# A change to a kernel

A Trainium2 kernel in Tile for eight cores. Each change is traced through the code before it is run; then its result is given, and at the end why.

## The inputs

The reference program's inputs, by name, type and shape, before any split over the cores:

~~~text
x: bfloat16 [4, 384, 64, 64]
L0_conv_ln_w: bfloat16 [384]
L0_conv_ln_b: bfloat16 [384]
L0_conv_in_proj_w: bfloat16 [1536, 384]
L0_conv_conv_w: bfloat16 [768, 1, 4]
L0_conv_conv_b: bfloat16 [768]
L0_conv_x_proj_w: bfloat16 [56, 768]
L0_conv_dt_w: bfloat16 [768, 24]
L0_conv_dt_b: bfloat16 [768]
L0_conv_A_log: bfloat16 [768, 16]
L0_conv_D: bfloat16 [768]
L0_conv_out_proj_w: bfloat16 [384, 768]
L1_conv_w_qkv: bfloat16 [1152, 384]
L1_conv_b_qkv: bfloat16 [1152]
L1_conv_w_proj: bfloat16 [384, 384]
L1_conv_b_proj: bfloat16 [384]
L1_conv_rel_bias: bfloat16 [12, 7, 7]
~~~

## The kernel

This version passes the check below. Parts that the changes do not touch are left out, as marked.

~~~python
from concourse import mybir
import concourse.bass as bass
from concourse.kernels.custom_comms.operand import DstId, remote_transfer
from concourse.libnrt import (
    TRN2_NUM_CORES_PER_NODE as NODE,
    PhysicalAddress,
    get_dma_mask_from_physical,
    logical_to_physical_core_id,
)
from concourse.masks import make_identity
BF = mybir.dt.bfloat16
F32 = mybir.dt.float32
ALU = mybir.AluOpType
AF = mybir.ActivationFunctionType
AX = mybir.AxisListType
T = 512
NCH = 8
# ... lines 18 to 38 left out
def kernel(tc, ins, outs):
    nc = tc.nc
    out = outs[0]
    V, S, G, PE = nc.vector, nc.scalar, nc.gpsimd, nc.tensor
    pid = nc.partition_id()
    half = pid % 2
    RG = [list(range(8))]
# ... lines 46 to 48 left out
    def gather(buf, cuts):
        dst = buf[:, 1:8]
        with tc.collective(replica_groups=RG, shared_outs=[dst], sems=len(cuts) + 1) as c:
            passed = c.remote_sem_update_broadcast(c.sems[len(cuts)]).ins
            for arm in tc.SwitchCoreId([mybir.EngineType.Pool], n=arms):
# ... lines 54 to 67 left out
    def swap(dst, src):
        with tc.collective(replica_groups=RG, shared_outs=[dst], sems=2) as c:
            passed = c.remote_sem_update_broadcast(c.sems[1]).ins
            n = 0
            for arm in tc.SwitchCoreId([mybir.EngineType.Pool], n=arms):
# ... lines 73 to 84 left out
    cc_dram = [nc.dram_tensor(f"cc_dram{k}", [16, T], BF) for k in range(NCH)]
    dg_dram = [[nc.dram_tensor(f"dg_dram{k}_{q}", [128, 4, 4, 128], BF) for q in range(4)] for k in range(2)]
    bias_dram = [nc.dram_tensor(f"bias_dram{q}", [64, 12 * ks], BF) for q, ks in enumerate((14 * 14, 10 * 22))]
    v_dram = nc.dram_tensor("v_dram", [2660, 12 * 33], BF)
    with tc.sbuf_pool(name="const", bufs=1) as cp, tc.sbuf_pool(name="big", bufs=1) as bigp:
        ident = cp.tile([128, 128], BF, name="ident")
        make_identity(nc, ident[:])
# ... lines 92 to 95 left out
        R = bigp.tile([128, 3, 70, 64], BF, name="R")
        xp = bigp.tile([128, 3, 38, 70], BF, name="xp")
        XE = 27
        bm = [bigp.tile([128, 12, ks], BF, name=f"bm{q}") for q, ks in enumerate((196, 220))]
        def x_rows(r0, r1):
            for c in range(3):
                V.tensor_copy(xp[:, c, r0:r1, 3:67], R[:, c, bass.ds(half * 32 + r0, r1 - r0), :])
            for c in range(3):
                G.tensor_copy(xp[:, c, r0:r1, 0:3], xp[:, c, r0:r1, 3:4].to_broadcast([128, r1 - r0, 3]))
                G.tensor_copy(xp[:, c, r0:r1, 67:70], xp[:, c, r0:r1, 66:67].to_broadcast([128, r1 - r0, 3]))
        Gs = cp.tile([128, 3, 384], BF, name="Gs")
        wqT = cp.tile([128, 3, 1152], BF, name="wqT")
# ... lines 108 to 121 left out
        so2 = cp.tile([128, 3, 2], F32, name="so2")
        xsum = cp.tile([128, 3, NCH], F32, name="xsum")
        xsq = cp.tile([128, 3, NCH], F32, name="xsq")
# ... lines 125 to 135 left out
        def finish_stats(sp, pp, mean_e2, so):
            hl = sp.tile([128, 3, 2, 2], BF, name="hl")
            V.tensor_scalar(out=hl[:, :, 0, :], in0=mean_e2[:], scalar1=1.0 / 12.0, scalar2=None, op0=ALU.mult)
            V.scalar_tensor_tensor(out=hl[:, :, 1, :], in0=mean_e2[:], scalar=1.0 / 12.0, in1=hl[:, :, 0, :], op0=ALU.mult,
                                   op1=ALU.subtract)
            ps = pp.tile([128, 3, 2, 2], F32, tag="misc", name="gst")
            for m in range(3):
                for k in range(3):
                    PE.matmul(ps[:, m], lhsT=Gs[:, k, m * 128 : (m + 1) * 128], rhs=hl[:, k],
                              start=(k == 0), stop=(k == 2))
            g = sp.tile([128, 3, 2], F32, name="gstat")
            V.tensor_reduce(out=g[:], in_=ps[:].rearrange("p m s q -> p m q s"), axis=AX.X, op=ALU.add)
            v = sp.tile([128, 3], F32, name="gvar")
            V.scalar_tensor_tensor(out=v[:], in0=g[:, :, 0], scalar=-1.0, in1=g[:, :, 0], op0=ALU.mult, op1=ALU.mult)
            V.scalar_tensor_tensor(out=v[:], in0=g[:, :, 1], scalar=EPS, in1=v[:], op0=ALU.add, op1=ALU.add)
            G.tensor_tensor(out=so[:, :, 0], in0=v[:], in1=mhalf[:, 0:3], op=ALU.pow)
            V.scalar_tensor_tensor(out=so[:, :, 1], in0=g[:, :, 0], scalar=-1.0, in1=so[:, :, 0], op0=ALU.mult, op1=ALU.mult)
        with tc.sbuf_pool(name="prep", bufs=1) as wp, tc.psum_pool(name="prepps", bufs=2) as pp:
            wrow = wp.tile([128, 2, 3, 384], BF, name="wrow")
            wsrc = ins["L0_conv_in_proj_w"].rearrange("(j hh t p) c -> hh p j t c", j=2, hh=2, p=128)
            def load_x(ct, hf):
                nc.sync.dma_start(
                    out=R[:, ct, 3 + 32 * hf : 35 + 32 * hf, :],
# ... lines 159 to 191 left out
            def bn(ct, st, q):
                V.bn_stats(out=st[:, q, :], in_=R[:, ct, 3 + q * 8 : 11 + q * 8, :].rearrange("p a b -> p (a b)"))
            def aggr(st, n, dst):
                mv = wp.tile([128, 2], F32, tag="mv", bufs=2, name="mv")
                V.bn_aggr(out=mv[:], in_=st[:, 0:n])
                V.scalar_tensor_tensor(out=dst[:, 1:2], in0=mv[:, 0:1], scalar=mv[:, 0:1], in1=mv[:, 1:2],
                                       op0=ALU.mult, op1=ALU.add)
                V.tensor_copy(dst[:, 0:1], mv[:, 0:1])
            def act_squares(ct, r0, r1, slot):
                jk = wp.tile([128, 2048], BF, tag="jk", bufs=2, name="jk")
                S.activation(out=jk[:, 0 : (r1 - r0) * 64], in_=R[:, ct, 3 + r0 : 3 + r1, :], func=AF.Square,
                             accum_out=acc[:, 1, slot : slot + 1])
            def row_sums(ps, ct, q0, q1, lo, hi):
                for q in range(q0, q1):
                    PE.matmul(ps[:], lhsT=ident[:], rhs=R[:, ct, 3 + q * 8 : 11 + q * 8, :].rearrange("p a b -> p (a b)"),
                              start=(q == lo), stop=(q == hi - 1))
            def reduce_sums(ps, slot):
                jk = wp.tile([128, 2048], BF, tag="jk", bufs=2, name="jk")
                S.activation(out=jk[:, 0:512], in_=ps[:], func=AF.Identity, accum_out=acc[:, 0, slot : slot + 1])
            with tc.manual_schedule(engines={mybir.EngineType.DVE, mybir.EngineType.Activation, mybir.EngineType.Pool, mybir.EngineType.PE}):
                warm0 = wp.tile([128, 1], F32, name="warm0")
                S.activation(out=warm0[:], in_=mhalf[:, 0:1], func=AF.Exp)
# ... lines 214 to 223 left out
                for b in range(4):
                    G.tensor_copy(sel[:, b, :], ident[0:4, b : b + 1].to_broadcast([4, 128]))
# ... lines 226 to 244 left out
                def transposed(hf, copy):
                    for k in range(3):
                        ps = pp.tile([128, 768], BF, tag="tr", name="psT")
                        for i in range(3):
                            PE.transpose(ps[:, i * 128 : (i + 1) * 128], wrow[:, hf, i, k * 128 : (k + 1) * 128], ident[:])
                        copy(out=WTr[:, k, hf * 384 : (hf + 1) * 384], in_=ps[:, 0:384])
                        V.tensor_scalar(out=WT[:, k, hf * 384 : (hf + 1) * 384], in0=WTr[:, k, hf * 384 : (hf + 1) * 384],
                                        scalar1=lnwf[:, k : k + 1], scalar2=None, op0=ALU.mult)
# ... lines 253 to 260 left out
                S.activation(out=cmx[:], in_=pscm[:, 0:384], func=AF.Copy, scale=-1.0 / 384.0)
                for k in range(3):
                    G.tensor_tensor(out=WT[:, k, 0:384], in0=cmx[:], in1=WT[:, k, 0:384], op=ALU.add)
# ... lines 264 to 270 left out
                V.tensor_scalar(out=me2a[:], in0=me2a[:], scalar1=0.625, scalar2=None, op0=ALU.mult)
                V.tensor_tensor(out=acc[:, 1, 0:1], in0=acc[:, 1, 0:1], in1=acc[:, 1, 1:2], op=ALU.add)
                V.tensor_scalar(out=me1[:, 1, :], in0=acc[:, :, 0], scalar1=1.0 / 4096.0, scalar2=None, op0=ALU.mult)
                V.scalar_tensor_tensor(out=me1[:, 2, :], in0=acc[:, :, 2], scalar=1.0 / 4096.0, in1=me2a[:],
                                       op0=ALU.mult, op1=ALU.add)
                finish_stats(wp, pp, me1, so1)
# ... lines 277 to 280 left out
                S.activation(out=An[:], in_=al[:], func=AF.Exp)
                pscm = transposed(1, S.copy)
                V.tensor_scalar(out=cmz, in0=pscm[:, 0:384], scalar1=-1.0 / 384.0, scalar2=None, op0=ALU.mult)
# ... lines 284 to 289 left out
                V.tensor_scalar(out=An[:], in0=An[:], scalar1=-1.0, scalar2=None, op0=ALU.mult)
                ps = pp.tile([128, 768], BF, tag="tr", name="psT2")
                for dt in range(3):
                    PE.transpose(ps[:, dt * 64 : dt * 64 + 56], xprow[:, dt * 128 : (dt + 1) * 128], ident[0:56, 0:56])
# ... lines 294 to 298 left out
                for dt in range(3):
                    PE.transpose(ps[0:24, dt * 128 : (dt + 1) * 128], dtrow[:, dt, :], ident[:])
# ... lines 301 to 304 left out
        NJ = NCH * 48
        with (
# ... lines 307 to 310 left out
            tc.psum_pool(name="psb", bufs=2, reuse_waits="tile") as psbp,
            tc.psum_pool(name="psm", bufs=2, reuse_waits="tile") as psm,
        ):
            st = [dict() for _ in range(NCH)]
            dAs = []
            for m in range(NB):
                t = p1.tile([128, 2, T], BF, name=f"dA{m}")
                G.memset(t[:, :, 0:1], 0.0)
                dAs.append(t)
            sq_v = xpm[:, 5184 : 5184 + 3 * T].rearrange("p (c t) -> p c t", c=3)
            xdx_v = xpm[0:80, 6720 : 6720 + T]
            jk = xpm[:, 7232 : 7232 + T]
            def rows(k):
                return R[:, :, 3 + 8 * k : 11 + 8 * k, :].rearrange("p c a b -> p c (a b)")
            fill = []
            def mps(name, shape=None, dtype=F32):
                shape = shape or [128, T]
                if fill:
                    fill[0] += 1
                    if fill[0] % 2:
                        return psbp.tile(shape, dtype, tag="b", name=name)
                return psm.tile(shape, dtype, tag="m", name=name)
            def f_sq(k, ct):
                if ct == 0:
                    st[k]["sq"] = sq_v
                S.activation(out=st[k]["sq"][:, ct, :], in_=rows(k)[:, ct, :], func=AF.Square, scale=so1[:, ct, 0:1],
                             bias=so1[:, ct, 1:2])
            def f_stat(k):
# ... lines 339 to 341 left out
                for b in range(4):
                    tb = slice(b * 128, (b + 1) * 128)
                    for ct in range(3):
                        PE.matmul(ps[:, b, 0:2], lhsT=rows(k)[:, ct, tb], rhs=shl[:, ct, :], start=(ct == 0), stop=False)
                        PE.matmul(ps[:, b, 0:2], lhsT=ones[:], rhs=ohl[:, ct, :], start=False, stop=(ct == 2))
                    for ct in range(3):
                        PE.matmul(ps[:, b, 2:3], lhsT=d["sq"][:, ct, tb], rhs=ones[:, 0:1], start=(ct == 0), stop=(ct == 2))
            def f_var(k, q):
                d = st[k]
                if q == 0:
                    m = d["lnm"] = p2.tile([128, 4, 3], F32, tag="lnm", name="lnm")
                    V.tensor_scalar(out=m[:], in0=d["ps_stat"][:], scalar1=1.0 / 384.0, scalar2=None, op0=ALU.mult)
                    return
                m = d["lnm"]
                if q == 1:
                    V.tensor_tensor(out=m[:, :, 0], in0=m[:, :, 0], in1=m[:, :, 1], op=ALU.add)
                elif q == 2:
                    v = d["lnv"] = p2.tile([128, 4], F32, tag="lnv", name="lnv")
                    V.scalar_tensor_tensor(out=v[:], in0=m[:, :, 0], scalar=-1.0, in1=m[:, :, 0], op0=ALU.mult, op1=ALU.mult)
                else:
                    v = d["lnv"]
                    V.scalar_tensor_tensor(out=v[:], in0=m[:, :, 2], scalar=EPS, in1=v[:], op0=ALU.add, op1=ALU.add)
# ... lines 364 to 368 left out
            def f_rT(k):
                d = st[k]
                ps = mps("ps_rT", [4, 128], BF)
                PE.transpose(ps[:], d["lnr"][:], ident[:])
                d["ps_rT"] = ps
            def f_rTe(k, copy=None):
                d = st[k]
                r = p2.tile([4, 128], BF, tag="rT", name="rT")
                (copy or S.copy)(out=r[:], in_=d["ps_rT"][:])
# ... lines 378 to 384 left out
            def f_rb(k, copy=None):
                d = st[k]
                rb = p2.tile([128, T], BF, tag="rb", name="rb")
                (copy or S.copy)(out=rb[:], in_=d["ps_rb"][:])
# ... lines 389 to 395 left out
            def f_xr(k):
                d = st[k]
                xr = p2.tile([128, 3, T], BF, tag="xr", name="xr")
                V.tensor_tensor(out=xr[:], in0=rows(k), in1=d["rb"][:].unsqueeze(1).to_broadcast([128, 3, T]), op=ALU.mult)
                d["xr"] = xr
                xb = p2.tile([128, 3, T + 3], BF, tag="xb", name="xb")
# ... lines 402 to 404 left out
                else:
                    G.tensor_copy(xb[:, :, 0:3], st[k - 1]["xb"][:, :, T : T + 3])
# ... lines 407 to 413 left out
            def f_xbv(k, i):
                V.tensor_scalar(out=st[k]["xb"][:, i, 3 : T + 3], in0=st[k].pop(("in", i))[:], scalar1=wbias[:, i : i + 1],
                                scalar2=None, op0=ALU.add)
            def f_zv(k, i):
                d = st[k]
                if i == 0:
                    d["zs"] = p3.tile([128, 3, T], BF, tag="zs", bufs=3, name="zs")
                V.tensor_scalar(out=d["zs"][:, i, :], in0=d.pop(("in", 3 + i))[:], scalar1=wbias[:, 3 + i : 4 + i],
                                scalar2=None, op0=ALU.add)
            def f_zr(k, i):
                d = st[k]
                if i == 0:
                    d["zs"] = p3.tile([128, 3, T], BF, tag="zs", bufs=3, name="zs")
                S.activation(out=d["zs"][:, i, :], in_=d.pop(("in", 3 + i))[:], func=AF.Identity, bias=wbias[:, 3 + i : 4 + i])
            def f_zsv(k):
                zs = st[k]["zs"]
                S.activation(out=zs[:], in_=zs[:], func=AF.Silu)
            def f_xb(k, i):
                S.activation(out=st[k]["xb"][:, i, 3 : T + 3], in_=st[k].pop(("in", i))[:], func=AF.Identity,
                             bias=wbias[:, i : i + 1])
            def yps(m, name):
                return psy.tile([128, T], F32, tag=f"y{m % 2}", name=name)
            cv_turn = {(k + 2, 0): 3 * k for k in range(NCH)}
            cv_turn[1, 2] = 1
            def f_conv(k, i, m0=0, m1=4):
# ... lines 439 to 441 left out
                for kk in range(m0, m1):
                    PE.matmul(ps[:], lhsT=cwd[:, i, kk, :], rhs=st[k]["xb"][:, i, kk : kk + T], start=(kk == 0), stop=(kk == 3))
            def f_xc(k, i):
                d = st[k]
                if i == 0:
                    d["xc"] = p3.tile([128, 3, T], BF, tag="xc", bufs=3, name="xc")
                S.activation(out=d["xc"][:, i, :], in_=d.pop(("cv", i))[:], func=AF.Silu, bias=cb[:, i : i + 1])
# ... lines 449 to 453 left out
            def f_xd(k, copy=None):
                d = st[k]
                xd = p2.tile([80, T], BF, tag="xd", name="xd")
                d["xd"] = xd
                (copy or S.copy)(out=xd[:], in_=d["ps_xd"][0:80, :])
            def f_xsp(k):
                ps = mps("ps_xs")
                st[k]["ps_xs"] = ps
                for q, t in enumerate((st[k]["xd"], st[k]["xdx"])):
                    PE.matmul(ps[0:80, :], lhsT=ident[0:80, 0:80], rhs=t[:], start=(q == 0), stop=(q == 1))
            def f_xse(k):
                xs = p2.tile([80, T], BF, tag="xs", name="xs")
                st[k]["xs"] = xs
                S.copy(out=xs[:], in_=st[k]["ps_xs"][0:80, :])
# ... lines 468 to 470 left out
            def f_xs(k):
                xs = p2.tile([80, T], BF, tag="xs", name="xs")
                st[k]["xs"] = xs
                V.tensor_tensor(out=xs[:], in0=st[k]["xd"][:],
                                in1=st[k]["xdx"], op=ALU.add)
# ... lines 476 to 505 left out
            def f_loadC(k, q):
                Cb = p3.tile([128, 4, T], BF, tag="Cb", bufs=4, name="Cb")
                st[k]["Cb", q] = Cb
                nc.sync.dma_start(out=Cb[:], in_=cc_dram[k][4 * q : 4 * q + 4, :].unsqueeze(0).to_broadcast([128, 4, T]))
            def f_bTp():
                ps = mps("ps_bT", [128, 4, 80], BF)
                for b in range(4):
                    PE.transpose(ps[:, b, :], st[0]["xs"][:, b * 128 : (b + 1) * 128], ident[0:80, 0:80])
                st[0]["bT"] = ps
            def f_bT():
                bT = p1.tile([128, 2, 4], BF, name="bT")
                V.tensor_copy(bT[:], st[0].pop("bT")[:, :, 32:34].rearrange("p b n -> p n b"))
                V.tensor_tensor(out=st[0]["Dg", 0][:, 0:2], in0=ident[:].unsqueeze(1).unsqueeze(1).to_broadcast([128, 2, 4, 128]),
                                in1=bT[:].unsqueeze(3).to_broadcast([128, 2, 4, 128]), op=ALU.mult)
# ... lines 520 to 523 left out
            def f_sp(k, i):
                d = st[k]
                if i == 0:
                    d["dt"] = p2.tile([128, 3, T], BF, tag="dt", name="dtt")
                S.activation(out=d["dt"][:, i, :], in_=d.pop(("dtp", i))[:], func=AF.Softplus, bias=dtb[:, i : i + 1])
                d["sp"] = i + 1
            def f_u(k, i=None):
# ... lines 531 to 534 left out
                V.tensor_tensor(out=d["u"][:, c], in0=d["dt"][:, c], in1=d["xc"][:, c], op=ALU.mult)
            def f_utp(k, i):
# ... lines 537 to 541 left out
                for b in range(4):
                    PE.transpose(ps[:, b, :], d["u"][:, i, b * 128 : (b + 1) * 128], ident[:])
            def f_ut(k, i, copy=None):
                d = st[k]
                (copy or S.copy)(out=d["uT"][:, i], in_=d.pop(("utp", i))[:])
            def f_a0p(k):
                d = st[k]
                t = p1.tile([128, 3, NS], F32, tag="a0p", name="a0p")
                G.tensor_tensor(out=t[:], in0=An[:], in1=d["dt"][:, :, 0:1].to_broadcast([128, 3, NS]), op=ALU.mult)
                d["a0p"] = t
            def f_a0(k):
                d = st[k]
                t = p2.tile([128, 3, NS], F32, tag="a0", name="a0")
                S.activation(out=t[:], in_=d["a0p"][:], func=AF.Exp)
                d["a0"] = t
            def f_ah(k, i):
                d = st[k]
                t = p3.tile([128, NS], BF, tag="ah", name="ah")
                G.tensor_tensor(out=t[:], in0=d["a0"][:, i, :], in1=carry[:, i, :], op=ALU.mult)
                d["ah", i] = t
            def f_yz(k, i):
                d = st[k]
                d["yz"] = d["ys"]
                V.tensor_tensor(out=d["yz"][:, i, :], in0=d["y"][i][:], in1=d["zs"][:, i, :], op=ALU.mult)
            def f_yzs(k, i):
                d = st[k]
                V.tensor_tensor(out=d["ys"][:, i, :], in0=d["ys"][:, i, :], in1=d["zs"][:, i, :], op=ALU.mult)
            def f_ye(k, i):
                d = st[k]
                if i == 0:
                    d["ys"] = p1.tile([128, 3, T], BF, tag="ys", name="ys")
                S.copy(out=d["ys"][:, i, :], in_=d["y"][i][:])
            def f_yz3(k):
                d = st[k]
                d["yz"] = d["ys"]
                V.tensor_tensor(out=d["yz"][:], in0=d["ys"][:], in1=d["zs"][:], op=ALU.mult)
# ... lines 578 to 583 left out
            def f_own(k, c):
                d = st[k]
                if c == 0:
                    d["own"] = p1.tile([128, 3, T], BF, tag="own", name="own")
                S.copy(out=d["own"][:, c, :], in_=d.pop(("op", c))[:])
            def f_pox(k):
                pt = p1.tile([128, 3, T], BF, tag="pt", name="pt")
                st[k]["pt"] = pt
                swap(pt[:], st[k]["own"][:])
            def f_resp(k, c):
                d = st[k]
                ps = mps("ps_r")
                d["rp", c] = ps
                PE.matmul(ps[:], lhsT=ident[:], rhs=d["own"][:, c, :], start=True, stop=False)
                PE.matmul(ps[:], lhsT=ident[:], rhs=rows(k)[:, c, :], start=False, stop=False)
                PE.matmul(ps[:], lhsT=ident[:], rhs=d["pt"][:, c, :], start=False, stop=True)
# ... lines 600 to 610 stand in the diff
            def where(j):
                return j // 48, j % 48 // 16, j % 16
            def e_exp(j):
                k, i, n = where(j)
                S.activation(out=dAs[j // 2 % NB][:, j % 2, 1:T], in_=st[k]["dt"][:, i, 1:T], func=AF.Exp, scale=An[:, i, n : n + 1])
            def e_b(j):
                k, i, n = where(j)
                d = st[k]
                if j % 2 == 0:
                    bps[j // 2] = psbp.tile([128, 2, T], F32, tag="b", name="b_ps")
                t = bps[j // 2][:, j % 2, :]
                thin = not any(f.__name__ in PE_SIDE for f, _ in ev.get(j - 2, ()))
                for b in ((1, 2) if thin else ()) + (1, 2, 3, 0):
                    PE.matmul(t[:, b * 128 : (b + 1) * 128], lhsT=d["uT"][:, i, b, :], rhs=d["Dg", n // 4][:, n % 4, b, :],
                              start=True, stop=(b > 0 or k == 0))
                if k > 0:
                    PE.matmul(t[:, 0:1], lhsT=ident[:], rhs=d["ah", i][:, n : n + 1], start=False, stop=True)
            def e_scan(j):
                k, i, n = where(j)
                if n % 4 == 0:
                    hs[k, i, n // 4] = p3.tile([128, 4, T], BF, tag="h", bufs=5, name="h")
                V.tensor_tensor_scan(out=hs[k, i, n // 4][:, n % 4 : n % 4 + 2, :].rearrange("p a t -> p (a t)"),
                                     data0=dAs[j // 2 % NB][:].rearrange("p a t -> p (a t)"),
                                     data1=bps.pop(j // 2)[:].rearrange("p a t -> p (a t)"), initial=0.0,
                                     op0=ALU.mult, op1=ALU.add)
            def e_hc(j, m, eng):
# ... lines 637 to 639 left out
                if k < NCH - 1:
                    G.tensor_copy(carry[:, i, n + 1 - m : n + 1], h[:, sl, T - 1])
                eng.tensor_tensor(out=h[:, sl, :], in0=h[:, sl, :], in1=st[k]["Cb", n // 4][:, sl, :], op=ALU.mult)
# ... lines 643 to 646 left out
            def e_y(k, i, n):
                PE.matmul(st[k]["y"][i][:], lhsT=ident[:], rhs=hs[k, i, n // 4][:, n % 4, :], start=False, stop=(n == NS - 1))
# ... lines 649 to 653 left out
            def unit(f, p, i, a, m):
                at(a, f, p, i, 0, m)
                at(a + 1, f, p, i, m, 4)
# ... lines 657 to 663 left out
            def place_pre1(b0, p):
# ... lines 665 to 669 left out
                for i in range(3):
                    unit(f_inp, p, i, b0 + 16 + 2 * i, 2)
                    at(b0 + 18 + 2 * i, f_xb, p, i)
                    unit(f_inp, p, 3 + i, b0 + 22 + 2 * i, 2)
                    at(b0 + 24 + 2 * i, f_zr, p, i)
                at(b0 + 31, f_zsv, p)
                for i in range(3):
                    unit(f_conv, p, i, b0 + (29, 31, 32)[i], (2, 3, 2)[i])
# ... lines 678 to 691 left out
            for k in range(NCH):
                b0 = 48 * k
                for i in range(3):
                    at(b0 + 16 * i + (10 if (k, i) == (0, 2) else 6), f_dx, k, i)
                    if (k, i) != (NCH - 1, 2):
                        at(y_slot(k, i, NS - 1) + 1, f_ye, k, i)
                    if k == NCH - 1 and i < 2:
                        at(y_slot(k, i, NS - 1) + 2, f_yzs, k, i)
                if k > 0:
                    p = k - 1
                    for i in range(3):
                        at(b0 + 10 + 2 * i, f_op, p, i)
                        at(b0 + 11 + 2 * i, f_own, p, i)
                        r0 = b0 + (50 if p < NCH - 2 else 40) + 3 * i
                        at(r0, f_resp, p, i)
                        at(r0 + 1, f_res, p, i)
                    at(b0 + 9, f_yz3, p)
                    at(b0 + 20, f_pox, p)
                    if k + 1 < NCH:
                        at(b0 + 7, f_xs, k + 1)
                        at(b0 + 8, f_bc, k + 1)
                        if k + 2 < NCH:
                            place_pre1(b0, k + 2)
                        place_pre2(b0, k + 1, b0 + 39, 2)
                    if k + 2 < NCH:
                        place_front(b0 + (2 if k == 1 else 0), k + 2)
            place_front(9, 2)
            for i in range(3):
                unit(f_conv, 1, i, 5 + 2 * i, 2)
# ... lines 721 to 726 left out
            for i in range(3):
                unit(f_inp, 0, 3 + i, 13 + 2 * i, 2)
                at(15 + 2 * i, f_zv, 0, i)
                unit(f_inp, 1, 3 + i, 19 + 2 * i, 2)
# ... lines 731 to 735 left out
            def f_edge():
                for c in range(3):
                    G.tensor_copy(R[:, c, 0:3, :], R[:, c, 3:4, :].to_broadcast([128, 3, 64]))
# ... lines 739 to 747 left out
            for k in range(1, NCH):
# ... lines 749 to 754 left out
            def f_wl(nm, src, pool, tag):
                t = pool.tile([128, 3 if tag == "xr" else 4, T], BF, tag=tag, bufs={"h": 5, "xr": 2}[tag], name="stg")
                nc.sync.dma_start(out=t[:, 0:3, 0:384], in_=src.rearrange("(t p) c -> p t c", p=128))
                stg[nm] = t
            def f_wt(nm, k):
                ps = mps("ps_w", [128, 384], BF)
                stg[nm, k] = ps
                for i in range(3):
                    PE.transpose(ps[:, i * 128 : (i + 1) * 128], stg[nm][:, i, k * 128 : (k + 1) * 128], ident[:])
            def f_wc(nm, k, copy=None):
                (copy or S.copy)(out=wdst[nm](k), in_=stg.pop((nm, k))[:])
            wqkv = ins["L1_conv_w_qkv"]
            wdst = {
                "op": lambda k: opT[:, k, :],
                "q": lambda k: wqT[:, k, 0:384],
                "k": lambda k: wqT[:, k, 384:768],
                "v": lambda k: wqT[:, k, 768:1152],
# ... lines 772 to 776 left out
            w0 = 48 * (NCH - 1)
# ... lines 778 to 802 left out
            def preload(func):
                S.activation(out=warm[:], in_=mhalf[:, 0:1], func=func)
            ACT_NS = {"f_sq": 707, "f_xb": 571, "f_xc": 571, "f_zr": 571, "f_zsv": 1560, "f_sp": 571, "f_own": 478, "f_ye": 478,
                      "f_xd": 478, "f_ut": 478, "f_res": 1150, "f_rb": 478, "f_rTe": 160, "f_a0": 133, "f_wc": 371}
# ... lines 807 to 815 left out
            bursts = [(11, 13), (36, 44)] + [(48 * k + 28, 48 * k + 35) for k in range(1, NCH - 1)]
# ... lines 817 to 826 left out
            with tc.manual_schedule():
                def dummy(n):
                    ps = psbp.tile([128, T], F32, tag="b", name="warm_ps")
                    for _ in range(n):
                        PE.matmul(ps[:], lhsT=ident[:], rhs=rows(0)[:, 0, :], start=True, stop=True)
# ... lines 832 to 842 left out
                for ct in range(3):
                    V.tensor_scalar(out=WT[:, ct, 0:384], in0=WT[:, ct, 0:384], scalar1=so1[:, ct, 0:1], scalar2=None,
                                    op0=ALU.mult)
# ... lines 846 to 856 left out
                for k in range(3):
                    G.tensor_tensor(out=WT[:, k, 384:768], in0=cmz, in1=WT[:, k, 384:768], op=ALU.add)
                for dt in range(3):
                    for k in range(4):
                        V.tensor_scalar(out=cwd[:, dt, k, :], in0=ident[:], scalar1=cwf[:, dt, k : k + 1], scalar2=None,
                                        op0=ALU.mult)
# ... lines 863 to 865 left out
                for dt in range(3):
                    V.tensor_scalar(out=Dd[:, dt, :], in0=ident[:], scalar1=Dvf[:, dt : dt + 1], scalar2=None, op0=ALU.mult)
# ... lines 868 to 878 left out
                for ct in range(3):
                    V.tensor_scalar(out=WT[:, ct, 384:768], in0=WT[:, ct, 384:768], scalar1=so1[:, ct, 0:1], scalar2=None,
                                    op0=ALU.mult)
# ... lines 882 to 919 left out
                for k in range(NCH):
# ... lines 921 to 939 left out
                    for args in summed.get(s, ()):
                        e_y(*args)
                    for f, args in ev.get(s, ()):
                        f(*args)
                        act_take(f.__name__)
                        clock["dve"] += DVE_NS.get(f.__name__, 0)
                    if s < NJ:
                        exps(s + int(lead.get(s, 3)))
                        if s >= 0 and lead[s] > 0:
                            exps(s + LA, clock["dve"] - 800)
                p = NCH - 1
                f_yz(p, 2)
                for i in range(3):
                    f_op(p, i)
# ... lines 954 to 962 stand in the diff
            tc.sbuf_pool(name="a3", bufs=3) as a3,
            tc.psum_pool(name="pS", bufs=4) as pS,
            tc.psum_pool(name="pT", bufs=1) as pT,
            tc.psum_pool(name="pO", bufs=1) as pO,
            tc.psum_pool(name="pM", bufs=2) as pM,
        ):
            vts = []
            for i in range(3):
                t = a1.tile([128, 12, 33], BF, name=f"vt{i}")
                G.memset(t[:, :, 32:33], 1.0)
                vts.append(t)
# ... lines 974 to 991 stand in the diff
            def q_bias():
                psq = pM.tile([128, 512], F32, tag="m", name="psq")
                for i in (0, 1, 2, 6, 7, 8):
                    for k in range(3):
                        PE.matmul(psq[:, i : i + 1], lhsT=wqT[:, k, i * 128 : (i + 1) * 128], rhs=o2b[:, k : k + 1],
                                  start=(k == 0), stop=(k == 2))
                V.tensor_tensor(out=bq[:], in0=psq[:, 0:3], in1=bqkv[:, 0:3], op=ALU.add)
                V.tensor_scalar(out=bq[:], in0=bq[:], scalar1=SC, scalar2=None, op0=ALU.mult)
                bvb = a1.tile([128, 3], BF, name="bvb")
                V.tensor_tensor(out=bvb[:], in0=psq[:, 6:9], in1=bqkv[:, 6:9], op=ALU.add)
                return bvb
            def p_bias(bvb):
                psp = pM.tile([128, 512], F32, tag="m", name="psp")
                for i in range(3):
# ... lines 1006 to 1008 left out
                V.tensor_tensor(out=bp[:], in0=psp[:, 0:3], in1=bproj[:], op=ALU.add)
            K = a1.tile([128, 3, 38, 70], BF, name="K")
# ... lines 1011 to 1024 left out
            def bank(spare, name):
                return pS.tile([128, 512], F32, tag="S", name=name) if spare else pM.tile([128, 512], F32, tag="m", name=name)
            def v_blk(i, spare=False):
                m = min(128, 2660 - i * 128)
                ps = bank(spare, "psV")
                for k in range(3):
                    PE.matmul(ps[0:m, 0:384], lhsT=xpf[:, k, i * 128 : i * 128 + m], rhs=wqs[:, k, 768:1152],
                              start=(k == 0), stop=(k == 2))
                yield
                t = vts[i % 3]
                S.copy(out=t[0:m, :, 0:32], in_=ps[0:m, 0:384].rearrange("p (h c) -> p h c", c=32))
                nc.sync.dma_start(out=v_dram[i * 128 : i * 128 + m, :], in_=t[0:m].rearrange("p h c -> p (h c)"))
            def q_blk(bi, i, spare=False):
                r0, QR, QC = bands[bi]
                nt = 32 // QC
                if i == 0:
                    ctx["Q", bi] = a2.tile([128, 3, nt, 2, 64], BF, tag="Q", name="Q")
                ps = bank(spare, "psQ")
                for k in range(3):
                    PE.matmul(ps[:, 0 : QR * 64], lhsT=wqs[:, k, i * 128 : (i + 1) * 128],
                              rhs=xp[:, k, 3 + r0 : 3 + r0 + QR, 3:67], start=(k == 0), stop=(k == 2))
                yield
                pv = ps[:, 0 : QR * 64].rearrange("p (a c s b) -> p a c s b", c=nt, s=2, b=QC)
                for ab in range(2):
                    o = ctx["Q", bi][:, i, :, ab, :].rearrange("p c (a b) -> p a c b", b=QC)
                    V.tensor_scalar(out=o, in0=pv[:, :, :, ab, :], scalar1=SC, scalar2=bq[:, i : i + 1], op0=ALU.mult,
                                    op1=ALU.add)
            def k_blk(i, k0, nk, spare=False):
                ps = bank(spare, "psK")
                for k in range(3):
                    PE.matmul(ps[:, 0 : nk * 70], lhsT=wqs[:, k, 384 + i * 128 : 384 + (i + 1) * 128],
# ... lines 1056 to 1062 stand in the diff
            def v_win(bi, t):
                r0, QR, QC = bands[bi]
                KR, KC = (QR + 6) // 2, QC + 6
                Vw = a3.tile([128, 2, 2, 12, 33], BF, tag="Vw", name="Vw")
                ctx["Vw", bi, t] = Vw
                for ab in range(2):
                    for j in range(2):
                        off = ((r0 + KR * j) * 70 + t * 2 * QC + QC * ab) * VE
                        src = bass.AP(tensor=vflat.tensor, offset=vflat.offset + off,
                                      ap=[[70 * VE, KR], [VE, KC], [1, VE]])
                        nc.sync.dma_start(out=Vw[0 : KR * KC, ab, j].rearrange("p h c -> p (h c)"), in_=src)
            def stage_s(u):
                bi, t, g = groups[u]
                r0, QR, QC = bands[bi]
                KR, KC = QR + 6, QC + 6
                Qt = ctx["Q", bi]
                out = []
                for hh in range(4):
                    pb = 32 * hh
                    ps = pS.tile([128, KR * KC], F32, tag="S", name="psS")
                    for ab in range(2):
                        c0 = t * 2 * QC + QC * ab
                        PE.matmul(ps[64 * ab : 64 * ab + 64, :], lhsT=Qt[pb : pb + 32, g, t, ab, :],
                                  rhs=K[pb : pb + 32, g, r0 : r0 + KR, c0 : c0 + KC], start=True, stop=True)
                    out.append(ps)
                ctx["S", u] = out
            def stage_e(u):
                bi, t, g = groups[u]
                r0, QR, QC = bands[bi]
                ks = (QR + 6) * (QC + 6)
                bmt = bm[0 if QR == 8 else 1]
                P = a3.tile([128, 4, ks], BF, tag="P", name="P")
                sn = a2.tile([128, 4, ks], F32, tag="sn", name="sn")
                nm = a3.tile([128, 4], F32, tag="nm", name="nm")
                ctx["P", u] = P
                for hh, ps in enumerate(ctx.pop(("S", u))):
                    V.tensor_tensor_reduce(out=sn[:, hh, :], in0=ps[:], in1=bmt[:, g * 4 + hh, :], scale=-1.0,
                                           scalar=3.0e38, op0=ALU.add, op1=ALU.min, accum_out=nm[:, hh : hh + 1])
                    S.activation(out=P[:, hh, :], in_=sn[:, hh, :], func=AF.Exp, scale=-1.0, bias=nm[:, hh : hh + 1])
            def stage_t(u):
# ... lines 1103 to 1105 left out
                P = ctx.pop(("P", u))
                pt_ps = pT.tile([128, 4, 2, 128], BF, tag="pt", name="pt_ps")
                for hh in range(4):
                    for j in range(2):
                        for _ in range(2 if hh < 2 and not units.get(u + 1) else 1):
                            PE.transpose(pt_ps[0:kh, hh, j, :], P[:, hh, j * kh : (j + 1) * kh], ident[:])
                ctx["pt", u] = pt_ps
            def stage_c(u):
# ... lines 1114 to 1118 left out
                V.tensor_copy(PTt[0:kh], ctx.pop(("pt", u))[0:kh])
            def stage_v(u):
# ... lines 1121 to 1123 left out
                PTt = ctx.pop(("PT", u))
# ... lines 1125 to 1134 left out
            def norm(bi, t):
                O = ctx.pop("O")
# ... lines 1137 to 1139 left out
                V.tensor_tensor(out=On[:].rearrange("p (h c) -> p h c", c=32), in0=O[:, :, 0:32],
                                in1=ri[:].unsqueeze(2).to_broadcast([128, 12, 32]), op=ALU.mult)
                ctx["On", bi, t] = On
            def o_tr(bi, t):
                On = ctx.pop(("On", bi, t))
                po_ps = pM.tile([128, 3, 128], BF, tag="m", name="po_ps")
                for k in range(3):
                    PE.transpose(po_ps[:, k, :], On[:, k * 128 : (k + 1) * 128], ident[:])
# ... lines 1148 to 1150 left out
                S.copy(out=ctx["OT", bi][:, :, t, :], in_=po_ps[:])
            Rf = R[:].rearrange("p c a b -> p (c a b)")
            def proj(bi, c):
# ... lines 1154 to 1163 left out
                ps = pM.tile([128, 512], F32, tag="m", name="psF")
# ... lines 1165 to 1169 left out
                if last:
                    PE.matmul(ps[:, 0:N], lhsT=ident[:], rhs=xr, start=False, stop=True)
                yield
                fin = ctx["ev", bi][:, 0, c, :]
                S.activation(out=fin, in_=ps[:, 0:N], func=AF.Identity, bias=bp[:, c : c + 1])
                if not last:
                    fin = fin.rearrange("p (a b) -> p a b", b=64)
                    G.tensor_tensor(out=fin, in0=fin, in1=xr, op=ALU.add)
                if c == 2:
                    send(bi)
            Rf = R[:].rearrange("p c a b -> p (c a b)")
# ... lines 1181 to 1184 left out
            def store(bi):
                r0, QR, QC = bands[bi]
                ev = ctx.pop(("ev", bi))
                for arm in tc.SwitchCoreId([mybir.EngineType.SP], n=arms):
                    if arm.logical % 8 == 0:
                        for sl in cuts(bi):
                            for b in range(4):
                                for h in range(2) if sl.stop - sl.start > 1 else (slice(0, 2),):
                                    rows = out[b, 128 * sl.start : 128 * sl.stop].rearrange("(t p) (h a) b -> p h t a b", p=128, h=2)
                                    if isinstance(h, slice):
                                        nc.sync.dma_start(
                                            out=rows[:, :, 0, r0 : r0 + QR, :].rearrange("p h a b -> p h (a b)"),
                                            in_=ev[:, 2 * b : 2 * b + 2, sl.start],
                                        )
                                    else:
                                        nc.sync.dma_start(
                                            out=rows[:, h, :, r0 : r0 + QR, :].rearrange("p t a b -> p t (a b)"),
# ... lines 1202 to 1206 left out
            def v_range(bi):
                k0, nk = new_rows(bi)
                return range(0 if bi == 0 else (k0 * 70 + 127) // 128, min(21, ((k0 + nk) * 70 + 127) // 128))
            NU = len(groups)
            early, units = {}, {}
            pend = []
            def flush(n):
                while len(pend) > n:
                    for _ in pend.pop(0):
                        pass
            def unit(gen, room=1):
                flush(room)
                next(gen)
                pend.append(gen)
# ... lines 1221 to 1238 left out
            for bi in range(1, len(bands)):
                u0, u1 = first[bi - 1], first[bi]
                k0, nk = new_rows(bi)
                queue += [(0, u1 - 5, 1152, v_blk, (i,)) for i in v_range(bi)]
                queue += [(0, u1 - 2, 840, k_blk, (i, r, 4)) for i in range(3) for r in range(k0, k0 + nk, 4)]
                queue += [(u0, u1 - 2, 192 * bands[bi][1], q_blk, (bi, i)) for i in range(3)]
            end = first[len(bands) - 1] - 1
            mean = (sum(n[2] for n in queue) + sum(load.get(u, 0) for u in range(end))) / end
            for u in range(end):
                while queue:
                    ready = [n for n in queue if n[0] <= u]
                    due = [n for n in queue if n[1] <= u]
                    behind = sum(load.get(v, 0) for v in range(u + 1)) - mean * (u + 1)
                    if due:
                        n = due[0]
                    elif ready and behind + ready[0][2] / 2 <= 0 and load.get(u, 0) < 1.5 * mean:
                        n = ready[0]
                    else:
                        break
# ... lines 1258 to 1283 stand in the diff
                        stage_c(u - 1)
                    if 0 <= u - 2 < NU:
                        stage_v(u - 2)
# ... lines 1287 to 1293 stand in the diff
class _Tagged:
    def __init__(self, pool, tag):
        self.pool, self.tag = pool, tag
    def tile(self, shape, dtype, tag=None, name=None):
        return self.pool.tile(shape, dtype, tag=self.tag, name=name)
~~~

## The check

Each version is built for the chip and then run in the instruction-level simulator with its race detector on. The run must end, and the outputs must be finite and agree with the reference within bounds. A version can fail by a data race, a semaphore race, a deadlock, NaN or inf, wrong values, a read of memory that it has not written, or a refusal by the build. The simulator fills memory that was never written with NaN and refuses most reads of bytes that still belong to an earlier tile. Tile gives a tile its slot at its first write; tiles of one tag take their slots in the order in which the code first writes them, while other ready work may be reordered; a deadlock over slots is found when the kernel is built. The race detector takes semaphore waits and drains, with what follows from them, as order. Queue order serves between TensorE's matmuls and transposes, except in the row-tile case below; on another engine it does not order a compute instruction's write after an earlier compute instruction's read, whatever the distance. It also counts as data races, when nothing orders them, two engines on one PSUM bank and 32-partition quadrant, reads included; two matmuls from different row tiles of one tiling mode into one bank and quadrant; and two Pool instructions in which different Q7 cores both read or both write the same 16 partitions, the cores being counted from each operand's start partition. A wait on an engine's compute instruction covers its earlier compute instructions. Most reads of SBUF or PSUM bytes last written under another tensor's name are refused, padding included.

## Change 1, to the kernel above

~~~diff
--- before.py
+++ after.py
@@ -600,11 +600,7 @@
             def f_res(k, c):
                 ps = st[k].pop(("rp", c))
                 S.activation(out=rows(k)[:, c, :], in_=ps[:], func=AF.Identity, accum_out=xsum[:, c, k : k + 1])
-                if k < NCH - 1:
-                    S.activation(out=jk, in_=ps[:], func=AF.Square, accum_out=xsq[:, c, k : k + 1])
-                else:
-                    V.tensor_tensor_reduce(out=jk, in0=ps[:], in1=rows(k)[:, c, :], scale=1.0, scalar=0.0, op0=ALU.mult,
-                                           op1=ALU.add, accum_out=xsq[:, c, k : k + 1])
+                S.activation(out=jk, in_=ps[:], func=AF.Square, accum_out=xsq[:, c, k : k + 1])
             bps, hs = {}, {}
             PE_SIDE = {"f_in1", "f_inp", "f_conv", "f_op", "f_resp", "f_dtp", "f_xdp", "f_rbp", "f_dx", "f_stat"}
             ev = {}
@@ -954,9 +950,23 @@
                     f_own(p, i)
                 f_pox(p)
                 x_rows(0, XE)
+                d = st[p]
+                tb = [psbp.tile([128, 2, T], F32, tag="b", name="ps_r") for _ in range(2)]
+                rp = [tb[0][:, 0, :], tb[0][:, 1, :], tb[1][:, 0, :]]
                 for c in range(3):
-                    f_resp(p, c)
-                    f_res(p, c)
+                    PE.matmul(rp[c], lhsT=ident[:], rhs=d["own"][:, c, :], start=True, stop=False)
+                    PE.matmul(rp[c], lhsT=ident[:], rhs=rows(p)[:, c, :], start=False, stop=False)
+                ps = psm.tile([128, T], F32, tag="m", name="warm_ps")
+                for _ in range(3):
+                    PE.matmul(ps[:], lhsT=ident[:], rhs=rows(0)[:, 0, :], start=True, stop=True)
+                for c in range(3):
+                    PE.matmul(rp[c], lhsT=ident[:], rhs=d["pt"][:, c, :], start=False, stop=True)
+                    S.activation(out=rows(p)[:, c, :], in_=rp[c], func=AF.Identity, accum_out=xsum[:, c, p : p + 1])
+                    V.tensor_tensor_reduce(out=jk, in0=rp[c], in1=rows(p)[:, c, :], scale=1.0, scalar=0.0, op0=ALU.mult,
+                                           op1=ALU.add, accum_out=xsq[:, c, p : p + 1])
+                ps = psm.tile([128, T], F32, tag="m", name="warm_ps")
+                for _ in range(4):
+                    PE.matmul(ps[:], lhsT=ident[:], rhs=rows(0)[:, 0, :], start=True, stop=True)
         with (
             tc.sbuf_pool(name="a1", bufs=1) as a1,
             tc.sbuf_pool(name="a2", bufs=2) as a2,
@@ -974,18 +984,22 @@
             for c in range(3):
                 G.tensor_copy(R[:, c, 67:70, :], R[:, c, 66:67, :].to_broadcast([128, 3, 64]))
             me2 = a1.tile([128, 3, 2], F32, name="me2")
-            V.tensor_reduce(out=me2[:, :, 0], in_=xsum[:], axis=AX.X, op=ALU.add)
-            V.tensor_reduce(out=me2[:, :, 1], in_=xsq[:], axis=AX.X, op=ALU.add)
-            V.tensor_scalar(out=me2[:], in0=me2[:], scalar1=1.0 / 4096.0, scalar2=None, op0=ALU.mult)
-            finish_stats(a1, _Tagged(pM, "m"), me2, so2)
-            x_rows(XE, 38)
             wqs = a1.tile([128, 3, 1152], BF, name="wqs")
-            for o, n in ((768, 384), (0, 768)):
-                for k in range(3):
-                    V.tensor_scalar(out=wqs[:, k, o : o + n], in0=wqT[:, k, o : o + n], scalar1=so2[:, k, 0:1], scalar2=None,
-                                    op0=ALU.mult)
             o2b = a1.tile([128, 3], BF, name="o2b")
-            V.tensor_copy(o2b[:], so2[:, :, 1])
+            with tc.manual_schedule(engines={mybir.EngineType.PE, mybir.EngineType.DVE, mybir.EngineType.Activation}):
+                V.tensor_reduce(out=me2[:, :, 0], in_=xsum[:], axis=AX.X, op=ALU.add)
+                V.tensor_reduce(out=me2[:, :, 1], in_=xsq[:], axis=AX.X, op=ALU.add)
+                V.tensor_scalar(out=me2[:], in0=me2[:], scalar1=1.0 / 4096.0, scalar2=None, op0=ALU.mult)
+                finish_stats(a1, _Tagged(pM, "m"), me2, so2)
+                ps = pM.tile([128, 512], F32, tag="m", name="warm_ps")
+                for _ in range(6):
+                    PE.matmul(ps[:], lhsT=ident[:], rhs=R[:, 0, 3:11, :], start=True, stop=True)
+                V.tensor_copy(o2b[:], so2[:, :, 1])
+                for o, n in ((0, 768), (768, 384)):
+                    for k in range(3):
+                        V.tensor_scalar(out=wqs[:, k, o : o + n], in0=wqT[:, k, o : o + n], scalar1=so2[:, k, 0:1],
+                                        scalar2=None, op0=ALU.mult)
+                x_rows(XE, 38)
             SC = 32.0 ** -0.5
             bq = a1.tile([128, 3], F32, name="bq")
             bp = a1.tile([128, 3], F32, name="bp")
@@ -1056,7 +1070,7 @@
                               rhs=xp[:, k, k0 : k0 + nk, :], start=(k == 0), stop=(k == 2))
                 yield
                 o, src = K[:, i, k0 : k0 + nk, :], ps[:, 0 : nk * 70].rearrange("p (a b) -> p a b", b=70)
-                if spare:
+                if spare and i == 0:
                     V.tensor_copy(o, src)
                 else:
                     S.copy(out=o, in_=src)
@@ -1258,26 +1272,34 @@
                     queue.remove(n)
                     place(u, n[3], *n[4], w=n[2])
             with tc.manual_schedule(engines={mybir.EngineType.PE, mybir.EngineType.DVE, mybir.EngineType.Activation}):
-                for i in v_range(0):
-                    unit(v_blk(i, True), 3)
-                unit(k_blk(0, 0, 7, True), 3)
-                unit(k_blk(0, 7, 7, True), 3)
                 bvb = q_bias()
-                unit(q_blk(0, 0, True), 3)
-                for i in (1, 2):
-                    unit(k_blk(i, 0, 7, True), 3)
-                    unit(k_blk(i, 7, 7, True), 3)
-                    unit(q_blk(0, i, True), 3)
+                vs = list(v_range(0))
+                def kq(i):
+                    unit(k_blk(i, 0, 7, True))
+                    unit(k_blk(i, 7, 7, True))
+                    unit(q_blk(0, i, True))
+                def vv(n):
+                    for _ in range(n):
+                        unit(v_blk(vs.pop(0)))
+                kq(0)
+                vv(3)
+                stage_s(0)
+                stage_e(0)
+                vv(2)
+                kq(1)
+                vv(3)
+                stage_s(1)
+                vv(len(vs))
+                kq(2)
                 flush(0)
                 v_win(0, 0)
-                stage_s(0)
                 for u in range(max(max(early), max(units)) + 2):
                     flush(0)
                     if u == 1:
                         p_bias(bvb)
                     for f, args in early.get(u, ()):
                         f(*args)
-                    if u < NU:
+                    if 0 < u < NU:
                         stage_e(u)
                     if 0 <= u - 1 < NU:
                         stage_t(u - 1)
@@ -1287,7 +1309,7 @@
                     here = units.get(u, ())
                     for f, args in here[:1]:
                         unit(f(*args))
-                    if u + 1 < NU:
+                    if 0 < u < NU - 1:
                         stage_s(u + 1)
                     for f, args in here[1:]:
                         unit(f(*args))
~~~

### Trace

1. Hunks in order.
 - `f_res`: the last-chunk DVE branch goes; touches `jk`, `xsq`.
 - Tail of the scan phase: two `psbp` tiles of tag "b" ([128, 2, T] F32, two banks each) replace the `f_resp`/`f_res` calls; two `psm` "m" tiles take warm matmuls; `rows(p)`, `xsum`, `xsq`, `jk`.
 - Statistics: `wqs` and `o2b` tiles are made earlier; the work moves into a `manual_schedule`; a `pM` "m" warm tile; `x_rows(XE, 38)` comes last; the `wqs` loop order changes.
 - `k_blk`: the DVE copy is kept only for i == 0.
 - Start of attention: `q_bias` first, `kq`/`vv` interleaved with `stage_s(0)`, `stage_e(0)`, `stage_s(1)`; touches `pS` tag "S" (4 slots) and `pM` tag "m" (2 slots).
 - Loop guards: `stage_e` and the `stage_s(u + 1)` call both skip u = 0.

2. `f_res`. Is it still called with k = 7? The placement loop uses p = k - 1, so p is at most 6, and the tail no longer calls it. For k up to 6 the two ACT activations are what the old branch issued. Closed.

3. Tail banks. `rp = [tb[0][:, 0, :], tb[0][:, 1, :], tb[1][:, 0, :]]`: T = 512 F32 values are 2 KiB, one bank each, so the three open groups lie in three banks. The Trainium skill's PSUM page states that a `first_mm` clears bits over the whole bank of its output on the quadrants written. The warm matmuls with `start=True` go to `psm` tiles, which are other banks, so the partial sums survive until the `pt` matmul with `start=False`. Closed.

4. Tail collisions. For c = 0, ACT reads `rp[0]` and writes `rows(p)[:, 0, :]`; DVE then reads `rp[0]` and that same `rows(p)` slice, so DVE follows ACT by data. Meanwhile PE writes `rp[1]` and ACT reads `rp[1]`, in another bank. The last PE write of `rp[c]` precedes ACT by data. The `rows(p)` read as a matmul operand comes before the ACT write, an order Tile tracks. `tensor_tensor_reduce` has one PSUM input and one SBUF input, within the rule of at most one from PSUM. Closed.

5. Tail slots. `psbp` has 2 slots and both are wanted at once. Does anything printed still hold one? The b tiles go through `bps.pop` in `e_scan`, and the `f_op` tiles are drained by `f_own(p, i)` before `tb`. The `psm` warm tiles have no readers, so only their matmuls hold them. Closed on the printed lines.

6. Statistics. `finish_stats` writes `so2`; then `o2b` and `wqs` read it. The warm matmul has `rhs=R[:, 0, 3:11, :]`, 8 x 64 = 512 columns into `ps[:]` of 512; `q_blk` likewise feeds a three-dimensional `rhs` to a flat output. R rows 3 to 10 are chunk 0, written earlier. The pM tiles come in the order gst, warm, psq with 2 slots; gst is read by the `tensor_reduce` inside `finish_stats` before psq is needed. `x_rows(XE, 38)` still precedes any block that reads `xp` rows 27 and up. `wqs` is complete in program order before `k_blk`. Closed.

7. `k_blk`: for i = 1 and 2 the evacuation is `S.copy`, a PSUM read on ACT, which is legal. Closed, apart from what it does to queue order in step 11.

8. Start, first part. `unit(gen)` has room 1, so it flushes to one pending and then holds two. `kq(0)`: after k(0,0), k(0,7), q(0,0) pending is [k(0,7), q]. `vv(3)`: v0 drains k(0,7), v1 drains q, v2 drains v0; pending is [v1, v2]. So K and Q of i = 0 have their evacuations written before `stage_s(0)`. `v_range(0)` with 14 rows gives (980 + 127) // 128 = 8 blocks, and 3 + 2 + 3 = 8 empties `vs`; `vv(0)` does nothing. v blocks without spare take `pM`: two pending fill two slots, and each unit flushes one before the next write. Closed.

9. pS slots up to `stage_s(1)`. `kq(0)` writes three S tiles, all evacuated by then. `stage_s(0)` makes one tile per `for hh in range(4)`, four in all, and `stage_e(0)` follows at once and reads all four, so they free. `kq(1)` takes three; `vv(3)` drains them: v5 drains k(1,7), v6 drains q(0,1). `stage_s(1)` then writes four more S tiles. With `tc.psum_pool(name="pS", bufs=4)` all four slots now hold scores of group 1.

10. Who frees them before the next S tile? The next lines are `vv(len(vs))`, empty, then `kq(2)`. Its `unit(k_blk(2, 0, 7, True))` passes spare, so `bank` returns `pS.tile([128, 512], F32, tag="S", name=name)`, a fifth live tile of a tag with four slots. The readers of group 1's scores are the `V.tensor_tensor_reduce(... in0=ps[:] ...)` of `stage_e(1)`. That call is under `if 0 < u < NU: stage_e(u)`; at u = 0 it is skipped, and it is reached only at u = 1, after `kq(2)`, `flush(0)` and `v_win`.

11. Could the order of engines still let it through? The block is `manual_schedule` over PE, DVE and Activation, so these queues keep the written order. PE: the matmuls of k(2,0), k(2,7) and q(0,2), in that order, the first waiting for an S slot. DVE: the evacuation of q(0,2), written by `flush(0)`, stands before the reductions of `stage_e(1)`. So k(2,0) waits for the release by DVE's `stage_e(1)`; DVE stands at the q(0,2) `tensor_scalar`; that waits for the PE matmul of q(0,2), behind k(2,0). This is a cycle. Putting k(2,·) on ACT does not help, since `q_blk` still evacuates on DVE. Even without that link, the tag's slots are given in written order, and the fifth tile comes before the readers that would free a slot.

12. Is the group's shape a way out? `stage_s` uses four heads for any group, so whichever (bi, t, g) group 1 is, four S tiles are held. No line gives "S" another `bufs`.

13. Remaining places. `stage_s(1)` before the loop and the skip at u = 0 agree, and `stage_s(2)` comes at u = 1 after `stage_e(1)`. The index sequence is complete, with no unwritten score tile read. No printed line shows a refusal by shape or operand.

14. Weighing. The tail and statistics hunks closed. The S-slot cycle of steps 9 to 11 does not depend on timing and is met when slots are given during the build. The forecast is a deadlock over the slots of `pS` tag "S" at `kq(2)`, before any simulation.

Verdict before the run: it deadlocks (chance of passing: 3 in 100).

### Result

The version deadlocked.

~~~text
concourse.bass_interp.DeadlockException: Deadlock detected!
Tile psK_14796 (needed by I-14797, InstMatmult from kernel.py::1069) is waiting for a slot of tag 'S' of pool 'pS' (bufs=4); all of that tag's slots are held by psS_14782, psS_14785, psS_14788, psS_14791.
Tile Vw_15131 (needed by I-15132, InstDMACopy from kernel.py::1087) is waiting for a slot of tag 'Vw' (without tag= or offset=, a tile's tag is its name) of pool 'a3' (bufs=3); all of that tag's slots are held by Vw_14814, Vw_14819, Vw_14944.
If the tiles on a line above must be live at the same time, raise bufs= for their tag or give some of them another tag.
Core 0, ins I-14798, InstMatmult from kernel.py::1069 deadlocked waiting for instruction I-14797, InstMatmult from kernel.py::1069 to start in instruction I-14798
Core 0, ins I-14799, InstMatmult from kernel.py::1069 deadlocked waiting for instruction I-14798, InstMatmult from kernel.py::1069 to start in instruction I-14799
Core 0, ins I-14806, InstTensorCopy from kernel.py::1076 deadlocked waiting for instruction I-14799, InstMatmult from kernel.py::1069 to complete in instruction I-14806
Core 0, ins I-14808, InstMatmult from kernel.py::1058 deadlocked waiting for 
~~~

## Trying a fix

Steps 9 to 11 found it: `psS_14782`, `psS_14785`, `psS_14788`, `psS_14791` are the tiles of `stage_s(1)`, and `psK_14796` is the first tile of `kq(2)`. The line on `Vw_15131` follows from the same stall. The blocks of `kq(2)` need slots outside tag "S"; the message is cut.

~~~diff
--- before.py
+++ after.py
@@ -1276,7 +1276,7 @@
                 vs = list(v_range(0))
                 def kq(i):
-                    unit(k_blk(i, 0, 7, True))
-                    unit(k_blk(i, 7, 7, True))
-                    unit(q_blk(0, i, True))
+                    unit(k_blk(i, 0, 7, i < 2))
+                    unit(k_blk(i, 7, 7, i < 2))
+                    unit(q_blk(0, i, i < 2))
                 def vv(n):
                     for _ in range(n):
~~~

With `i < 2` false, `bank` gives the three tiles of `kq(2)` tag "m" of `pM`. Two v blocks are pending there, filling both slots; each `unit` drains one before the next tile is written, so never more than two are live. `stage_s(1)` keeps its four S slots until `stage_e(1)`, and `stage_s(2)` comes after it. Both tags hold 512 F32 columns, so no space is added. A fault hidden behind the deadlock remains the main risk. Chance of passing: 85 in 100.

The patched version passed the check.

The pass confirms that the patch cures the fault; the patched version was not run on a chip. It keeps the interleaving and gives up the spare "S" slots for `kq(2)`, whose blocks now share `pM` with the v blocks. "need slots outside tag "S"" is too strong: `stage_s(1)` could instead move below `kq(2)` and the `flush(0)` after it, which was not run. The sentence on `Vw_15131` rested partly on left-out lines. No run tested the other hunks alone.

## Why change 1 failed

The rule is that a tile waits until a slot of its tag is free, and tiles of one tag are first written in the order of the code; it comes from the check's text. It becomes a deadlock here because `manual_schedule` also keeps the DVE queue in order, so the reductions that would free a slot stand behind work that the blocked tile holds up.

Before the change the spare blocks were all written, and their evacuations written by the `flush(0)`, before `stage_s(0)`. Each later `stage_s(u + 1)` followed `stage_e(u)`, so no block of tag "S" came between scores and their readers.

On a chip. The build stops while the instructions are being ordered, so no program exists and nothing reaches a chip.

The trace in hindsight. Steps 9 to 11 decided it. The last sentence of step 11 is false: without the DVE link, the written order of slots would not stop the reductions of `stage_e(1)`, which write no "S" tile and need only the scores of `stage_s(1)`; they could run and free a slot, so it is the in-order DVE queue that closes the cycle. Step 9 is loose on one point: k(1,0) is drained inside `kq(1)`, by the unit of q(0,1), and only the other two by `vv(3)`. Step 5 rested in part on left-out lines ("Closed on the printed lines"); the patched version keeps that code and passes, which settles the doubt in the simulator. The trace did not foresee the second line of the message, the waiting `Vw` tile, which is gone with the first.

To carry over. When a stage that holds slots of a tag is moved ahead of other work, list each later tile of that tag written before the stage's readers. Where the live tiles would pass `bufs`, check whether those readers depend on work that the blocked tile holds up, or sit on an in-order queue behind such work.
